# Two-layer transformer: causal attention, routed experts and a ternary MLP

A Trainium2 kernel in raw Bass, and a series of changes to it. Each change is traced through the code, then its result is given.

The kernel runs as a list of stages; in each, SP, Pool, ACT, DVE and PE have their own instruction stream, and `begin` and `end` hold the five together through `stage_done`. Inside a stage every hand-over is a counted semaphore, and a DVE result that the next DVE instruction needs is waited for as well. fp32 operands of the large products are split into a high and a low float32r part, in most of them ACT copying the high part and DVE subtracting to get the low one. Attention works one head per step: PE fills four causal row tiles of `s_ps` in `ORDER`, DVE takes the negated maxima, ACT applies Exp, Pool normalises, and PE transposes and multiplies by V while projections for later groups run as `jobs`. The expert stage streams weight chunks through two raw slots, gathers token rows by indirect DMA, and alternates `up` and `down` products on PE.

## The inputs

The reference program's inputs, by name, type and shape:

~~~text
L0_attn_x: float32 [4, 512, 512]
L0_attn_Wq: float32 [512, 512]
L0_attn_bq: float32 [512]
L0_attn_Wk: float32 [512, 128]
L0_attn_bk: float32 [128]
L0_attn_Wv: float32 [512, 128]
L0_attn_bv: float32 [128]
L0_attn_Wo: float32 [128, 512]
L0_attn_bo: float32 [512]
L0_ffn_w_gate: float32 [512, 8]
L0_ffn_w1: float32 [8, 512, 1024]
L0_ffn_w3: float32 [8, 512, 1024]
L0_ffn_w2: float32 [8, 1024, 512]
L1_attn_w_qkv: float32 [512, 1536]
L1_attn_w_out: float32 [512, 512]
L1_ffn_w_fc: float32 [1280, 512]
L1_ffn_w_proj: float32 [512, 1280]
~~~

## The kernel

This version passes the check below. Parts that the changes do not touch are left out, as marked.

~~~python
from contextlib import ExitStack
import concourse.bass as bass
from concourse import mybir
F32 = mybir.dt.float32
F32R = mybir.dt.float32r
BF16 = mybir.dt.bfloat16
I32 = mybir.dt.int32
ACT = mybir.ActivationFunctionType
ALU = mybir.AluOpType
AX = mybir.AxisListType.X
P = 128
BATCH, SEQ, D = 4, 512, 512
TOKENS = BATCH * SEQ
KC = D // P
RT = SEQ // P
NT = TOKENS // P
HD = 32
EXPERTS, TOPK, INNER = 8, 2, 1024
SOFTCAP = 30.0
HID = 1280
HM = HID // P
EPS = 1e-5
NEG = -1e30
SLOTS = 256
TILES = (TOPK * TOKENS + EXPERTS * (SLOTS - 1)) // SLOTS
NSLOT = TILES * SLOTS
SC = NSLOT // P
CH = 4
CW = INNER // CH
CSUB = CW // P
UPW = KC * CW
CHW = 2 * UPW + CSUB * D
def chain(eng, sem, start):
    count = [0]
    def link(ins):
        count[0] += 1
        ins.then_inc(sem, 1)
        eng.wait_ge(sem, start + count[0])
    return link
def repeat(eng, n, body):
    body(0, True)
    with eng.Fori(1, n) as i:
        body(i, False)
def one(ap, i, pattern):
    return ap[bass.ds(i, 1)].rearrange(pattern)
def build(nc, x, wq, bq, wk, bk, wv, bv, wo, bo, w_gate, w1, w3, w2, w_qkv, w_out, w_fc, w_proj, cos, sin, out):
    ctx = ExitStack()
    def dram(name, shape, dt=F32):
        return nc.dram_tensor(name, shape, dt).ap()
    xn_d = dram("xn_d", (TOKENS, D))
    xt0_d = [dram(f"xt0_{s}", (BATCH, P, KC * SEQ)) for s in ("hi", "lo")]
    xt1_d = [dram(f"xt1_{s}", (BATCH, P, KC * SEQ)) for s in ("hi", "lo")]
    r0_d = dram("r0_d", (TOKENS, D))
    r1_d = dram("r1_d", (TOKENS, D))
    slot_tok_d = dram("slot_tok_d", (NSLOT, 1))
    y_d = dram("y_d", (NSLOT, D))
    def sb(stack, name, shape, dt=F32, side="left"):
        return stack.enter_context(nc.sbuf_tensor(name, shape, dt, side=side))
    def ps(stack, name, shape, dt=F32):
        return stack.enter_context(nc.psum_tensor(name, shape, dt))
    def sem(name):
        return ctx.enter_context(nc.semaphore(name))
    stage_done = sem("stage_done")
    passed = sem("passed")
    def settle(eng):
        eng.sem_inc(passed, 1)
    def end(eng):
        eng.drain().then_inc(stage_done, 1)
    def begin(eng, k):
        if k:
            eng.wait_ge(stage_done, 5 * k)
    ident = sb(ctx, "ident", [P, P])
    ident_b = sb(ctx, "ident_b", [P, P], BF16)
    mask_b = sb(ctx, "mask_b", [P, P], BF16)
    before_b = sb(ctx, "before_b", [P, P], BF16)
# ... lines 76 to 86 left out
    def prepare_stage():
# ... lines 88 to 92 left out
        low = sb(st, "below", [P, KC, HID])
        sums = sb(st, "abs_sums", [P, 2, HM])
        tot = sb(st, "abs_tot", [P, 2])
        mean = sb(st, "abs_mean", [P, 2])
# ... lines 97 to 106 left out
        flat = [fc[:].rearrange("p a b -> p (a b)"), pr[:].rearrange("p a b -> p (a b)")]
        flatb = [fcb[:].rearrange("p a b -> p (a b)"), prb[:].rearrange("p a b -> p (a b)")]
        lowf = low[:].rearrange("p a b -> p (a b)")
        def sp(eng):
            eng.dma_start(fc[:], w_fc.rearrange("(n p) d -> p n d", p=P)).then_inc(loaded, 16)
            eng.dma_start(pr[:], w_proj.rearrange("(n p) h -> p n h", p=P)).then_inc(loaded, 16)
        def pool(eng):
# ... lines 114 to 126 left out
            for m in range(2):
                link(eng.tensor_scalar(lowf, flat[m], thr[:, m, 1:2], None, ALU.is_lt))
                link(eng.tensor_scalar(flat[m], flat[m], thr[:, m, 0:1], None, ALU.is_gt))
                link(eng.tensor_tensor(flatb[m], flat[m], lowf, ALU.subtract))
        def act(eng):
            eng.wait_ge(loaded, 32)
            for m in range(2):
                for n in range(HM):
                    part = flat[m][:, n * D:(n + 1) * D]
                    last = nc.scalar.activation(flatb[m][:, n * D:(n + 1) * D], part, ACT.Abs, accum_out=sums[:, m, n:n + 1])
            last.then_inc(abs_done, 1)
            for k in range(HM):
                eng.wait_ge(tern_t, k + 1)
                nc.scalar.copy(fcT[:, :, k * P:(k + 1) * P], tp_ps[k % 2][:]).then_inc(tern_copied, 1)
            for k in range(HM):
                eng.wait_ge(tern_t, HM + k + 1)
                nc.scalar.copy(projT[:, k, :], tp_ps[k % 2][:].rearrange("p a b -> p (a b)")).then_inc(tern_copied, 1)
        def dve(eng):
            eng.wait_ge(abs_done, 1)
            eng.tensor_reduce(tot[:], sums[:], AX, ALU.add).then_inc(tot_done, 1)
            eng.wait_ge(sum_done, 1)
            eng.tensor_scalar(mean[:], tot_ps[:], 1.0 / (HID * D), 1e-5, ALU.mult, ALU.max).then_inc(thr_done, 1)
            eng.wait_ge(thr_done, 1)
            eng.tensor_copy(fc_scale[:], mean[:, 0:1])
            eng.tensor_copy(proj_scale[:], mean[:, 1:2])
            eng.tensor_scalar(thr[:, :, 0], mean[:], 0.7, None, ALU.mult).then_inc(thr_done, 1)
            eng.tensor_scalar(thr[:, :, 1], mean[:], -0.7, None, ALU.mult).then_inc(thr_done, 1)
        def pe(eng):
            eng.wait_ge(const_done, 10)
# ... lines 156 to 167 left out
    LN_STEPS = 8
    def norm_buffers(stack, name):
        return dict(stats=sb(stack, name + "_stats", [P, RT, 6]), mv=sb(stack, name + "_mv", [P, RT, 2]),
                    var=sb(stack, name + "_var", [P, RT]), rstd=sb(stack, name + "_rstd", [P, RT]),
                    tmp=sb(stack, name + "_tmp", [P, RT]))
    def layer_norm(dve, src, ln, step, start, sqrt_done, sqrt_value):
        stats, mv, var, rstd, tmp = (ln[n] for n in ("stats", "mv", "var", "rstd", "tmp"))
        link = chain(dve, step, start)
        for t in range(RT):
            last = dve.bn_stats(stats[:, t, :], src[:, t, :])
        link(last)
        settle(dve)
        for t in range(RT):
            last = dve.bn_aggr(mv[:, t, :], stats[:, t, :])
        link(last)
        link(dve.tensor_scalar(var[:], mv[:, :, 1], EPS, None, ALU.add))
        dve.wait_ge(sqrt_done, sqrt_value)
        link(dve.reciprocal(rstd[:], rstd[:]))
        link(dve.tensor_tensor(tmp[:], rstd[:], rstd[:], ALU.mult))
        link(dve.tensor_tensor(tmp[:], tmp[:], var[:], ALU.mult))
        link(dve.tensor_scalar(tmp[:], tmp[:], -0.5, 1.5, ALU.mult, ALU.add))
        link(dve.tensor_tensor(rstd[:], rstd[:], tmp[:], ALU.mult))
    def normed(dve, src, dst, ln):
        for t in range(RT):
            last = dve.tensor_scalar(dst[:, t, :], src[:, t, :], ln["mv"][:, t, 0:1], ln["rstd"][:, t:t + 1],
                                     ALU.subtract, ALU.mult)
        return last
    routing = ExitStack()
    logits = sb(routing, "logits", [P, NT, EXPERTS])
    def norm_stage():
# ... lines 198 to 221 left out
        def pool(eng):
            def turn(b, first):
                eng.dma_start(xin[:], one(x_b, b, "a p t d -> (a p) t d")).then_inc(x_in, 16)
                eng.wait_ge(xn_ready, b + 1)
            repeat(eng, BATCH, turn)
        def sp(eng):
            eng.dma_start(wg[:], w_gate.rearrange("(k p) e -> p k e", p=P)).then_inc(wg_in, 16)
            def turn(b, first):
                eng.wait_ge(xn_ready, b + 1)
                eng.dma_start(one(xn_b, b, "a p t d -> (a p) t d"), xn[:]).then_inc(xn_stored, 16)
                eng.wait_ge(xtl_done, KC * b + KC)
                for s, t in enumerate((xth, xtl)):
                    eng.dma_start(one(xt0_d[s], b, "a p n -> (a p) n"),
                                  t[:].bitcast(F32).rearrange("p k n -> p (k n)")).then_inc(xt_stored, 16)
            repeat(eng, BATCH, turn)
            eng.wait_ge(xn_stored, 16 * BATCH)
            eng.wait_ge(xt_stored, 32 * BATCH)
        def act(eng):
            def turn(b, first):
# ... lines 241 to 251 left out
                nc.scalar.copy(logits[:].rearrange("p t e -> p (t e)")[:, bass.ds(b * (RT * EXPERTS), RT * EXPERTS)],
                               lg_ps[:]).then_inc(lg_copied, 1)
            repeat(eng, BATCH, turn)
        def dve(eng):
# ... lines 256 to 261 left out
            eng.tensor_tensor(wgl[:, :, 0:EXPERTS], wg[:], wgh[:, :, 0:EXPERTS].bitcast(F32),
                              ALU.subtract).then_inc(wg_split, 1)
            def turn(b, first):
                eng.wait_ge(x_in, 16 * b + 16)
# ... lines 266 to 272 left out
                for k in range(KC):
                    eng.wait_ge(xth_done, KC * b + k + 1)
                    eng.tensor_tensor(xtl[:, k, :], xt_ps[:, k, :], xth[:, k, :].bitcast(F32),
                                      ALU.subtract).then_inc(xtl_done, 1)
            repeat(eng, BATCH, turn)
        def pe(eng):
            eng.wait_ge(wg_split, 2)
            def turn(b, first):
# ... lines 281 to 289 left out
                for k in range(KC):
                    eng.wait_ge(xtl_done, KC * b + k + 1)
                    for w, v in ((wgh, xth), (wgh, xtl), (wgl, xth)):
                        last = eng.matmul(lgT_ps[:], w[:, k, :], v[:, k, :], start=(k == 0 and w is wgh and v is xth),
                                          stop=(k == KC - 1 and w is wgl))
                last.then_inc(lgT_done, 1)
                eng.wait_ge(lgT_copied, b + 1)
                if not first:
                    eng.wait_ge(lg_copied, b)
                    settle(eng)
                for t in range(RT):
                    last = eng.transpose(lg_ps[:, t * EXPERTS:(t + 1) * EXPERTS], lgT[:, t * P:(t + 1) * P],
                                         ident[0:EXPERTS, 0:EXPERTS])
                last.then_inc(lg_done, 1)
            repeat(eng, BATCH, turn)
        return dict(sp=sp, pool=pool, act=act, dve=dve, pe=pe)
    def route_stage():
        st = ExitStack()
        shape = [P, NT, EXPERTS]
# ... lines 309 to 360 left out
        def act(eng):
            nc.scalar.activation(probs[:], logits[:], ACT.Tanh, scale=1.0 / SOFTCAP).then_inc(tanh_done, 1)
            eng.wait_ge(exp_ready, 1)
            nc.scalar.activation(probs[:], work[:], ACT.Exp, scale=SOFTCAP).then_inc(exp_done0, 1)
        def pe(eng):
            eng.wait_ge(ahead_done, 1)
            flat = ahead[:].rearrange("p t e -> p (t e)")
            eng.matmul(rank_ps[:], before_b[:], chosen[:].rearrange("p t e -> p (t e)"), start=True, stop=False)
            eng.matmul(rank_ps[:], ones_b[:], flat[:, 0:NT * EXPERTS], start=False, stop=True)
            eng.matmul(count_ps[:], ones_b[:], flat[:, NT * EXPERTS:], start=True, stop=True).then_inc(rank_done, 1)
            eng.wait_ge(table_in, 16)
            eng.transpose(table_ps[:], table[:], ident[0:SC, 0:SC]).then_inc(table_t, 1)
        def dve(eng):
            link = chain(eng, r_step, 0)
            def over_e(ap):
                return ap.unsqueeze(2).to_broadcast(shape)
            eng.wait_ge(tanh_done, 1)
            link(eng.tensor_reduce(row[:], probs[:], AX, ALU.max))
            eng.tensor_tensor(work[:], probs[:], over_e(row[:]), ALU.subtract).then_inc(exp_ready, 1)
            eng.wait_ge(exp_done0, 1)
            link(eng.tensor_reduce(row[:], probs[:], AX, ALU.add))
# ... lines 382 to 403 left out
            for e in range(1, EXPERTS):
                link(eng.tensor_tensor(upto[:, e:e + 1], upto[:, e - 1:e], ntile[:, e:e + 1], ALU.add))
            link(eng.tensor_tensor(base[:], upto[:], ntile[:], ALU.subtract))
            link(eng.tensor_scalar(base[:], base[:], float(SLOTS), None, ALU.mult))
            link(eng.tensor_tensor(work[:], rank_ps[:].rearrange("p (t e) -> p t e", e=EXPERTS),
                                   base[:].unsqueeze(1).to_broadcast(shape), ALU.add))
            for k in range(TOPK):
                link(eng.tensor_tensor(picked[k][:], picked[k][:], work[:], ALU.mult))
                link(eng.tensor_reduce(slot_f[:, k, :], picked[k][:], AX, ALU.add))
            eng.tensor_copy(slot[:], slot_f[:]).then_inc(slot_done, 1)
# ... lines 414 to 421 left out
    def expert_stage():
        st = ExitStack()
        raw = sb(st, "w_raw", [P, 2, CHW])
        whi = sb(st, "w_hi", [P, CH, CHW], F32R)
        wlo = sb(st, "w_lo", [P, CH, CHW], F32R)
        xg = sb(st, "x_rows", [P, 2, D])
        xidx = sb(st, "x_idx", [P, 2], I32)
        xth = sb(st, "xs_hi", [P, KC, SLOTS], F32R)
        xtl = sb(st, "xs_lo", [P, KC, SLOTS], F32R)
        sg = sb(st, "silu", [P, 2, CSUB * SLOTS])
        hh = sb(st, "h", [P, 2, CSUB * SLOTS])
        hhi = sb(st, "h_hi", [P, 2, CSUB * SLOTS], F32R)
        hlo = sb(st, "h_lo", [P, 2, CSUB * SLOTS], F32R)
        ysb = sb(st, "y_rows", [P, 2, D])
        up_ps = [[ps(st, f"up{w}_{q}", [P, CSUB * SLOTS]) for w in (1, 3)] for q in range(2)]
        y_ps = ps(st, "y_ps", [P, 2, D])
        x_ps = ps(st, "x_ps", [P, KC, SLOTS])
        st.close()
        w_in = [sem(f"w_in{r}") for r in range(2)]
        whi_done, wlo_done = sem("whi_done"), sem("wlo_done")
        idx_done, x_in, xs_t, xsh_done, xsl_done = (sem(n) for n in ("xidx_done", "xrows_in", "xs_t", "xsh_done", "xsl_done"))
        up_done, silu_done, gated, h_hi_done, h_done = (sem(n) for n in ("up_done", "silu_done", "gated", "h_hi_done", "h_done"))
        used, y_copied, y_stored = (sem(n) for n in ("chunk_used", "y_copied", "y_stored"))
        w1_c = w1.rearrange("e (k p) i -> e p k i", p=P)
# ... lines 446 to 448 left out
        def sp(eng):
            def turn(i, first):
                e = eng.value_load(tile_expert[0:1, bass.ds(i, 1)], min_val=0, max_val=EXPERTS - 1)
                for c in range(CH):
                    r = c % 2
                    if not first or c >= 2:
                        eng.wait_ge(wlo_done, CH * i + c - 1)
                    for n, w in enumerate((w1_c, w3_c)):
                        eng.dma_start(raw[:, r, n * UPW:(n + 1) * UPW].rearrange("p (k j) -> p k j", k=KC),
                                      one(w, e, "a p k i -> (a p) k i")[:, :, c * CW:(c + 1) * CW]).then_inc(w_in[r], 16)
                    eng.dma_start(raw[:, r, 2 * UPW:CHW].rearrange("p (s d) -> p s d", s=CSUB),
                                  one(w2_c, e, "a c p s d -> (a c) p s d")[c]).then_inc(w_in[r], 16)
            repeat(eng, TILES, turn)
        def pool(eng):
            def turn(i, first):
                if not first:
                    eng.wait_ge(xs_t, i)
                eng.tensor_copy(xidx[:], slot_token[:, bass.ds(2 * i, 2)]).then_inc(idx_done, 1)
                eng.wait_ge(idx_done, i + 1)
                settle(eng)
                for h in range(2):
                    eng.indirect_dma_start(out=xg[:, h, :], out_offset=None, in_=xn_d,
                                           in_offset=bass.IndirectOffsetOnAxis(ap=xidx[:, h:h + 1], axis=0)
                                           ).then_inc(x_in, 16)
                eng.wait_ge(x_in, 32 * i + 32)
            repeat(eng, TILES, turn)
        def act(eng):
            def split(i, c):
                g, s, r = CH * i + c, c % CH, c % 2
                eng.wait_ge(w_in[r], 48 * (2 * i + c // 2 + 1))
                if not (isinstance(g, int) and g < CH):
                    eng.wait_ge(used, g - CH + 1)
                nc.scalar.copy(whi[:, s, :], raw[:, r, :]).then_inc(whi_done, 1)
            def xs_hi(i):
                eng.wait_ge(xs_t, i + 1)
                nc.scalar.copy(xth[:], x_ps[:]).then_inc(xsh_done, 1)
            def turn(i, first, last=False):
                for c in range(CH):
# ... lines 487 to 490 left out
                    if not (first and c < 2):
                        eng.wait_ge(gated, g - 1)
                    nc.scalar.activation(sg[:, c % 2, :], up_ps[c % 2][0][:], ACT.Silu).then_inc(silu_done, 1)
                    if c == 0 and not first:
                        y_rows(i - 1, first=False)
                    if not (last and c >= 2):
                        split(i, c + 2)
            def y_rows(i, first):
                eng.wait_ge(used, CH * i + CH)
                nc.scalar.copy(ysb[:], y_ps[:]).then_inc(y_copied, 1)
                eng.wait_ge(y_copied, i + 1)
                eng.dma_start(one(y_t, i, "a p h d -> (a p) h d"), ysb[:]).then_inc(y_stored, 16)
# ... lines 503 to 513 left out
        def dve(eng):
            def split(i, c):
                g, s, r = CH * i + c, c % CH, c % 2
                eng.wait_ge(whi_done, g + 1)
                eng.tensor_tensor(wlo[:, s, :], raw[:, r, :], whi[:, s, :].bitcast(F32), ALU.subtract).then_inc(wlo_done, 1)
            def xs_lo(i):
                eng.wait_ge(xsh_done, i + 1)
                eng.tensor_tensor(xtl[:], x_ps[:], xth[:].bitcast(F32), ALU.subtract).then_inc(xsl_done, 1)
            def turn(i, first, last=False):
                for c in range(CH):
                    g = CH * i + c
                    if c == CH - 1 and not last:
                        xs_lo(i + 1)
                    eng.wait_ge(silu_done, g + 1)
                    if not (first and c < 2):
                        eng.wait_ge(h_done, g - 1)
                    eng.tensor_tensor(hh[:, c % 2, :], sg[:, c % 2, :], up_ps[c % 2][1][:], ALU.mult).then_inc(gated, 1)
                    eng.wait_ge(gated, g + 1)
                    if not (first and c < 2):
                        eng.wait_ge(used, g - 1)
                    eng.tensor_copy(hhi[:, c % 2, :], hh[:, c % 2, :]).then_inc(h_hi_done, 1)
                    eng.wait_ge(h_hi_done, g + 1)
                    eng.tensor_tensor(hlo[:, c % 2, :], hh[:, c % 2, :], hhi[:, c % 2, :].bitcast(F32), ALU.subtract).then_inc(h_done, 1)
                    if not (last and c >= 2):
                        split(i, c + 2)
            split(0, 0)
            split(0, 1)
            xs_lo(0)
            turn(0, True)
            with eng.Fori(1, TILES - 1) as i:
                turn(i, False)
            turn(TILES - 1, False, last=True)
        def pe(eng):
            def rows_t(i, first):
                eng.wait_ge(x_in, 32 * i + 32)
                if not first:
                    eng.wait_ge(xsl_done, i)
                for k in range(KC):
                    for h in range(2):
                        last = eng.transpose(x_ps[:, k, h * P:(h + 1) * P], xg[:, h, k * P:(k + 1) * P], ident[:])
                last.then_inc(xs_t, 1)
            def up(i, c, first):
# ... lines 556 to 559 left out
                if not (first and c < 2):
                    eng.wait_ge(gated, g - 1)
                for n in range(2):
                    for j in range(CSUB):
                        step = 0
                        for k in range(KC):
                            at = slice(n * UPW + k * CW + j * P, n * UPW + k * CW + (j + 1) * P)
# ... lines 567 to 571 left out
            def down(i, c, first):
                g, q = CH * i + c, c % 2
                eng.wait_ge(h_done, g + 1)
                if c == 0 and not first:
                    eng.wait_ge(y_copied, i)
# ... lines 577 to 586 left out
            def turn(i, first, last=False):
                up(i, 1, first)
                down(i, 0, first)
                up(i, 2, first)
                down(i, 1, first)
                up(i, 3, first)
                if not last:
                    rows_t(i + 1, False)
                down(i, 2, first)
                if not last:
                    up(i + 1, 0, False)
                down(i, 3, first)
# ... lines 599 to 605 left out
    def mlp_stage():
# ... lines 607 to 624 left out
        r0_in, idx_done, yg_in = sem("r0_in"), sem("yidx_done"), sem("yg_in")
        yw_done, mixed = sem("yw_done"), sem("mixed")
        ln_step, sqrt_done, xn_ready = sem("ln1_step"), sem("ln1_sqrt_done"), sem("x1n_ready")
        xt_done, xth_done, xtl_done, xt_stored = (sem(n) for n in ("x1t_done", "x1th_done", "x1tl_done", "x1t_stored"))
# ... lines 629 to 634 left out
            def turn(b, first):
                if not first:
                    eng.wait_ge(res_done, b)
                eng.dma_start(x1[:], one(r0_b, b, "a p t d -> (a p) t d")).then_inc(r0_in, 16)
                eng.wait_ge(xtl_done, KC * b + KC)
                for s, t in enumerate((xth, xtl)):
                    eng.dma_start(one(xt1_d[s], b, "a p n -> (a p) n"),
                                  t[:].bitcast(F32).rearrange("p k n -> p (k n)")).then_inc(xt_stored, 16)
                eng.wait_ge(res_done, b + 1)
                eng.dma_start(one(r1_b, b, "a p t d -> (a p) t d"), res[:]).then_inc(res_stored, 16)
            repeat(eng, BATCH, turn)
            eng.wait_ge(xt_stored, 32 * BATCH)
            eng.wait_ge(res_stored, 16 * BATCH)
        def pool(eng):
            def turn(b, first):
                eng.tensor_copy(yidx[:], slot[:, :, bass.ds(RT * b, RT)]).then_inc(idx_done, 1)
                eng.wait_ge(idx_done, b + 1)
                if not first:
                    eng.wait_ge(mixed, 2 * b)
                    settle(eng)
                for k in range(TOPK):
                    for t in range(RT):
                        eng.indirect_dma_start(out=yg[:, k, t, :], out_offset=None, in_=y_d,
                                               in_offset=bass.IndirectOffsetOnAxis(ap=yidx[:, k, t:t + 1], axis=0)
                                               ).then_inc(yg_in, 16)
                for m in range(HM):
                    q = m % 2
                    eng.wait_ge(relu_done, HM * b + m + 1)
                    if not (first and m < 2):
                        eng.wait_ge(hlo_done, HM * b + m - 1)
                    eng.tensor_tensor(sq[:, q, :], relu[:, q, :], relu[:, q, :], ALU.mult).then_inc(sq_done, 1)
                eng.wait_ge(yg_in, 16 * TOPK * RT * (b + 1))
            repeat(eng, BATCH, turn)
        def act(eng):
            def turn(b, first):
# ... lines 670 to 676 left out
                for m in range(HM):
# ... lines 678 to 683 left out
                    eng.wait_ge(relu_done, g + 1)
                    nc.scalar.activation(hhi[:, q, :], relu[:, q, :], ACT.Square).then_inc(hhi_done, 1)
            repeat(eng, BATCH, turn)
        def dve(eng):
            def turn(b, first):
# ... lines 689 to 692 left out
                for k in range(TOPK):
                    for t in range(RT):
                        last = eng.scalar_tensor_tensor(x1[:, t, :], yg[:, k, t, :], yw[:, k, t:t + 1], x1[:, t, :],
                                                        ALU.mult, ALU.add)
                    last.then_inc(mixed, 1)
                    eng.wait_ge(mixed, 2 * b + k + 1)
                layer_norm(eng, x1, ln, ln_step, LN_STEPS * b, sqrt_done, b + 1)
                normed(eng, x1, xn, ln).then_inc(xn_ready, 1)
                if not first:
                    eng.wait_ge(xt_stored, 32 * b)
                for k in range(KC):
                    eng.wait_ge(xth_done, KC * b + k + 1)
                    eng.tensor_tensor(xtl[:, k, :], xt_ps[k % 2][:], xth[:, k, :].bitcast(F32),
                                      ALU.subtract).then_inc(xtl_done, 1)
                for m in range(HM):
                    q, g = m % 2, HM * b + m
                    eng.wait_ge(sq_done, g + 1)
                    eng.wait_ge(hhi_done, g + 1)
                    if not (first and m < 2):
                        eng.wait_ge(mlp_used, g - 1)
                    eng.tensor_tensor(hlo[:, q, :], sq[:, q, :], hhi[:, q, :].bitcast(F32), ALU.subtract).then_inc(hlo_done, 1)
                if not first:
                    eng.wait_ge(res_stored, 16 * b)
# ... lines 716 to 730 left out
                def hidden(m):
                    q, g = m % 2, HM * b + m
                    if not (first and m < 2):
                        eng.wait_ge(relu_done, g - 1)
                    for k in range(KC):
                        if m == 0:
                            eng.wait_ge(xtl_done, KC * b + k + 1)
                        for v in (xth, xtl):
                            last = eng.matmul(h_ps[q][:], fcT[:, k, m * P:(m + 1) * P], v[:, k, :],
                                              start=(k == 0 and v is xth), stop=(k == KC - 1 and v is xtl))
                    last.then_inc(hid_done, 1)
# ... lines 742 to 756 left out
    def rows(ap):
        return ap.rearrange("(k p) n -> p k n", p=P)
    def weights0_stage(W):
        st = ExitStack()
        G = 4
# ... lines 762 to 795 left out
                def halves(t):
                    flat = t[:].rearrange("p k n -> p (k n)") if len(t.shape) == 3 else t[:]
                    return flat.rearrange("p (h two i) -> p h two i", two=2, i=HD // 2)
# ... lines 799 to 805 left out
            def split(src, hi, lo):
                link(eng.tensor_copy(hi, src))
                link(eng.tensor_tensor(lo, src, hi.bitcast(F32), ALU.subtract))
# ... lines 809 to 818 left out
    def weights1_stage(W):
# ... lines 820 to 823 left out
        def sp(eng):
            eng.dma_start(raw[:, :, 0:3 * D], rows(w_qkv)).then_inc(w_in1, 16)
            eng.dma_start(raw[:, :, 3 * D:], rows(w_out)).then_inc(w_in1, 16)
        def act(eng):
            eng.wait_ge(w_in1, 32)
            for k in range(KC):
                nc.scalar.copy(W["hi"][:, k, :], raw[:, k, :]).then_inc(w_hi, 1)
        def dve(eng):
            for k in range(KC):
                eng.wait_ge(w_hi, k + 1)
                last = eng.tensor_tensor(W["lo"][:, k, :], raw[:, k, :], W["hi"][:, k, :].bitcast(F32), ALU.subtract)
            last.then_inc(w_lo, 1)
        return dict(sp=sp, act=act, dve=dve, pool=lambda e: None, pe=lambda e: None)
    WIDTH = [P * (i + 1) for i in range(RT)]
    ORDER = [3, 2, 0, 1]
    BANK_END = [0, 2, 2, 3]
    S_AT = [896, 1024, 512, 0]
    T_WIDTH = [SEQ - P * k for k in range(RT)]
    T_AT = [0, 512, 1024, 896]
    TRI = sum(WIDTH)
    def attention_stage(L, W, V_strip, groups, per_body, per_batch, rotated, xt_d, res_d, dst_d):
        NH = 4 * groups
        HB = 4 * per_body
        bodies = groups // per_body
        batches_per_body = per_body // per_batch if per_body >= per_batch else 1
        VW = P * per_batch
        XB = 2 if per_batch == 1 else 1
# ... lines 851 to 881 left out
        def jobs(s):
            out_ = []
            for back, parts in ((7, (0, 1)), (8, (2,)), (9, (3,))):
                g, left = divmod(s - back, 4)
                if left == 0 and 0 <= g < groups and (g + 1) % per_batch == 0:
                    out_ += [("out", g, t) for t in parts]
            g, j = s // 4 + 1, s % 4
            if 0 <= g < groups:
                fresh = g % per_batch == 0
                if rotated:
                    out_ += {0: [], 1: [("qA", g, 0), ("qB", g, 0)], 2: [("kA", g, 0), ("kB", g, 0)],
                             3: [("v", g, t) for t in range(RT)]}[j]
                else:
                    out_ += {0: [("q", g, 0)], 1: [("k", g, 0)], 2: [("v", g, 0), ("v", g, 1)] if fresh else [],
                             3: [("v", g, 2), ("v", g, 3)] if fresh else []}[j]
            return out_
# ... lines 898 to 902 left out
        class At:
            def __init__(self, i=None):
                self.i = i
            def __call__(self, value, per_body_):
                return value if self.i is None else value + per_body_ * (self.i - 1)
            def heads(self, v):
                return self(v, HB)
            def tiles(self, v):
                return self(v, RT * HB)
            def groups(self, v, times=1):
                return self(v, times * per_body)
            def jobs(self, v):
                return self(v, uses)
            def batches(self, v, times=1):
                return self(v, times * batches_per_body)
        def run(eng, step):
            for s in range(-4, HB):
                step(eng, s, At())
            if bodies > 2:
                with eng.Fori(1, bodies - 1) as i:
                    for s in range(HB, 2 * HB):
                        step(eng, s, At(i))
            for s in range(HB * (bodies - 1), NH + 6):
                step(eng, s, At())
        def last_out(g):
            before = ("out", g // per_batch * per_batch - 1, RT - 1)
            return number.get(before)
        def pe_step(eng, s, at):
            if 0 <= s < NH:
                g, j = divmod(s, 4)
                if j == 0:
                    if rotated:
                        eng.wait_ge(ql_done, at.groups(2 * g + 2, 2))
                    else:
                        eng.wait_ge(pj_free, at.jobs(number[("k", g, 0)] + 1))
                if s:
                    eng.wait_ge(exp_done, at.tiles(RT * s))
                r = slice(HD * j, HD * (j + 1))
                for i in ORDER:
# ... lines 942 to 944 left out
                    eng.matmul(s_ps[:, S_AT[i] + i * P:S_AT[i] + (i + 1) * P], ident_b[:], mask_b[:],
                               start=False, stop=True).then_inc(s_done, 1)
            m = s - 1
            if 0 <= m < NH:
# ... lines 949 to 957 left out
            if 0 <= m < NH:
                g, j = divmod(m, 4)
                eng.wait_ge(tl_done, at.heads(m + 1))
                if j == 0 and g:
                    eng.wait_ge(ol_done, at.groups(g))
                if j % 2 == 0:
                    eng.wait_ge(vl_done, at.groups(2 * g + j // 2 + 1, 2))
                for k in range(RT):
                    o = o_ps[:, k * P:SEQ]
# ... lines 967 to 971 left out
            for job in jobs(s):
# ... lines 973 to 980 left out
                if what == "out":
                    eng.wait_ge(ol_done, at.groups(g + 1))
                    c = slice(t * P, (t + 1) * P)
                    terms = [(a[:, k, c], w_[:, k, :]) for k in range(per_batch)
# ... lines 985 to 1006 left out
        def strip(t, half):
            return t[:, :, 320 * half:320 * (half + 1)].rearrange("p k (j c) -> p k j c", j=2)[:, :, :, 0:HD]
        def v_of(g, half):
            c = (g % per_batch) * P + 2 * HD * half
            return vf[:, :, c:c + 2 * HD].rearrange("p k (j d) -> p k j d", j=2)
        def strips_due(s):
            if s % 2 == 0 and 0 <= s < NH:
                return s // 4, s % 4 // 2
        def scale_of(what):
            return HD ** -0.5 if what[0] == "q" else 1.0
        def act_step(eng, s, at):
            if 0 <= s < NH:
                q = s % 2
                if s >= 2:
                    eng.wait_ge(t_done, at.heads(s - 1))
                for n, i in enumerate(ORDER):
                    eng.wait_ge(max_done, at.tiles(RT * s + BANK_END[n] + 1))
                    c = slice(S_AT[i], S_AT[i] + WIDTH[i])
                    nc.scalar.activation(probs[:, q, c], s_ps[:, c], ACT.Exp, bias=nmax[:, q, i:i + 1],
                                         accum_out=rsum[:, q, i:i + 1]).then_inc(exp_done, 1)
            m = s - 1
            if 0 <= m < NH:
                eng.wait_ge(t_done, at.heads(m + 1))
                if m >= 2:
                    eng.wait_ge(pv_done, at.heads(m - 1))
                nc.scalar.copy(pth[:, m % 2, :], t_ps[:, 0:TRI]).then_inc(th_done, 1)
# ... lines 1033 to 1046 left out
            for job in jobs(s):
# ... lines 1048 to 1051 left out
                if what.endswith("B"):
                    eng.wait_ge(ro_done, at.groups(2 * g + (what[0] == "k") + 1, 2))
                else:
                    eng.wait_ge(pj_done, at.jobs(number[job] + 1))
                if g >= 2:
                    eng.wait_ge(s_done, at.tiles(RT * 4 * (g - 1)))
                nc.scalar.activation(dst[:, g % 2, :], rot[:] if rotated else pj[:], ACT.Copy,
                                     scale=scale_of(what)).then_inc(qh_done, 1)
        def dve_step(eng, s, at):
            if 0 <= s < NH:
                q = s % 2
                for n, i in enumerate(ORDER):
                    eng.wait_ge(s_done, at.tiles(RT * s + BANK_END[n] + 1))
                    eng.tensor_reduce(nmax[:, q, i:i + 1], s_ps[:, S_AT[i]:S_AT[i] + WIDTH[i]], AX, ALU.max,
                                      negate=True).then_inc(max_done, 1)
            m = s - 1
            if 0 <= m < NH:
                eng.wait_ge(th_done, at.heads(m + 1))
                if m >= 2:
                    eng.wait_ge(pv_done, at.heads(m - 1))
                eng.tensor_tensor(ptl[:, m % 2, :], t_ps[:, 0:TRI], pth[:, m % 2, :].bitcast(F32),
                                  ALU.subtract).then_inc(tl_done, 1)
            if 0 <= s < NH:
                eng.wait_ge(exp_done, at.tiles(RT * s + RT))
                eng.reciprocal(rinv[:, s % 2, :], rsum[:, s % 2, :]).then_inc(rinv_done, 1)
            if s % 4 == 2 and 0 <= s - 6 < NH:
                g = (s - 6) // 4
                eng.wait_ge(oh_done, at.groups(g + 1))
                eng.tensor_tensor(otl[:, g % per_batch, :], o_ps[:], oth[:, g % per_batch, :].bitcast(F32),
                                  ALU.subtract).then_inc(ol_done, 1)
            if strips_due(s):
                g, half = strips_due(s)
                eng.wait_ge(vh_done, at.groups(2 * g + half + 1, 2))
                eng.tensor_tensor(strip(vl, half), v_of(g, half), strip(vh, half).bitcast(F32),
                                  ALU.subtract).then_inc(vl_done, 1)
            for job in jobs(s):
                what, g, t = job
                u = number[job]
                b = g // per_batch
                if what == "v":
                    if g and t == 0:
                        eng.wait_ge(vl_done, at.groups(2 * g, 2))
                    eng.wait_ge(pj_done, at.jobs(u + 1))
                    eng.tensor_copy(vf[:, t, :], pj[:, 0:VW]).then_inc(pj_free, 1)
                elif what == "out":
                    eng.wait_ge(pj_done, at.jobs(u + 1))
                    eng.wait_ge(res_in[t % 2], at.batches(16 * (2 * b + t // 2 + 1), 32))
                    if b or t >= 2:
                        eng.wait_ge(stored[t % 2], at.batches(16 * (2 * b + t // 2), 32))
                    eng.tensor_tensor(osb[:, t % 2, :], pj[:], res[:, t % 2, :], ALU.add).then_inc(pj_free, 1)
                elif what.endswith("A"):
                    eng.wait_ge(pj_done, at.jobs(u + 1))
                    eng.tensor_tensor(ra[:], pj[:], W["cos"][:], ALU.mult).then_inc(pj_free, 1)
                else:
                    turn = 2 * g + (what[0] == "k") + 1
                    src = pj
                    if rotated:
                        eng.wait_ge(pj_done, at.jobs(u + 1))
                        eng.tensor_tensor(rb[:], pj[:], W["sin"][:], ALU.mult).then_inc(pj_free, 1)
                        eng.wait_ge(pj_free, at.jobs(u + 1))
                        eng.tensor_tensor(rot[:], ra[:], rb[:], ALU.add).then_inc(ro_done, 1)
                        src = rot
                        eng.wait_ge(ro_done, at.groups(turn, 2))
                    hi, lo = (qh, ql) if what[0] == "q" else (kh, kl)
                    eng.wait_ge(qh_done, at.groups(turn, 2))
                    ins = eng.scalar_tensor_tensor(lo[:, g % 2, :], src[:], scale_of(what), hi[:, g % 2, :].bitcast(F32),
                                                   ALU.mult, ALU.subtract)
                    ins.then_inc(ql_done if rotated else pj_free, 1)
        def pool_step(eng, s, at):
            if 0 <= s < NH:
                eng.wait_ge(rinv_done, at.heads(s + 1))
                settle(eng)
                for i in ORDER:
                    c = slice(S_AT[i], S_AT[i] + WIDTH[i])
                    last = eng.tensor_scalar(probs[:, s % 2, c], probs[:, s % 2, c], rinv[:, s % 2, i:i + 1], None, ALU.mult)
                last.then_inc(norm_done, 1)
        res_t = res_d.rearrange("(t p) d -> t p d", p=P)
        dst_t = dst_d.rearrange("(t p) d -> t p d", p=P)
        def load_xt(eng, b, at):
            for t, src in ((xth, xt_d[0]), (xtl, xt_d[1])):
                eng.dma_start(t[:, b % XB].bitcast(F32).rearrange("p k n -> p (k n)"),
                              one(src, at.batches(b), "a p n -> (a p) n")).then_inc(xt_in[b % XB], 16)
        def load_res(eng, b, t, at):
            eng.dma_start(res[:, t % 2, :], one(res_t, at.batches(RT * b + t, RT), "a p d -> (a p) d")
                          ).then_inc(res_in[t % 2], 16)
        batches = groups // per_batch
        def sp_step(eng, s, at):
            for job in jobs(s):
# ... lines 1140 to 1152 left out
        def sp(eng):
            for b in range(XB):
                load_xt(eng, b, At())
            for t in range(2):
                load_res(eng, 0, t, At())
            run(eng, sp_step)
            for q in range(2):
                eng.wait_ge(stored[q], 16 * 2 * batches)
        return dict(sp=sp, pool=lambda e: run(e, pool_step), act=lambda e: run(e, act_step),
                    dve=lambda e: run(e, dve_step), pe=lambda e: run(e, pe_step))
    def strips(stack, L):
        return [sb(stack, f"v_strip_{s}_{L}", [P, RT, 640], F32R) for s in ("hi", "lo")]
    def with_zero_strips(stage, pair, done):
        def pool(eng):
            for t in pair:
                last = eng.memset(t[:].bitcast(F32), 0.0)
            last.then_inc(done, 1)
            eng.wait_ge(done, 1)
        return dict(stage, pool=pool)
# ... lines 1172 to 1204 left out
    def program(eng, name):
        for k, stage in enumerate(stages):
            begin(eng, k)
            stage[name](eng)
            if k + 1 < len(stages):
                end(eng)
    @block.sync
    def _(sp):
        program(sp, "sp")
    @block.gpsimd
    def _(pool):
        program(pool, "pool")
    @block.scalar
    def _(act):
        program(act, "act")
    @block.vector
    def _(dve):
        program(dve, "dve")
    @block.tensor
    def _(pe):
        program(pe, "pe")
    ctx.close()
NAMES = ["L0_attn_x", "L0_attn_Wq", "L0_attn_bq", "L0_attn_Wk", "L0_attn_bk", "L0_attn_Wv", "L0_attn_bv", "L0_attn_Wo",
         "L0_attn_bo", "L0_ffn_w_gate", "L0_ffn_w1", "L0_ffn_w3", "L0_ffn_w2", "L1_attn_w_qkv", "L1_attn_w_out",
         "L1_ffn_w_fc", "L1_ffn_w_proj"]
def kernel(**inputs):
# ... lines 1231 to 1235 left out
    angle = (np.arange(SEQ, dtype=np.float32)[None, :] * np.tile(inv_freq, P // (HD // 2))[:, None]).astype(np.float32)
    nc = bacc.Bacc("TRN2", target_bir_lowering=False, num_devices=1)
    arrays, args = {}, []
    for name in NAMES:
        a = np.ascontiguousarray(inputs[name])
        arrays[f"in_{name}"] = a
        args.append(nc.dram_tensor(f"in_{name}", a.shape, mybir.dt.from_np(a.dtype), kind="ExternalInput").ap())
    for name, a in (("cos", np.cos(angle)), ("sin", np.sin(angle))):
        arrays[f"in_{name}"] = a
        args.append(nc.dram_tensor(f"in_{name}", a.shape, F32, kind="ExternalInput").ap())
    args.append(nc.dram_tensor("out_0", (BATCH, SEQ, D), F32, kind="ExternalOutput").ap())
# ... lines 1247 to 1250 left out
~~~

## The check

Each version is built for the chip and then run in the instruction-level simulator with its race detector on. The run must end, and the outputs must be finite and agree with the reference within bounds. A version can fail by a data race (a PSUM bank conflict among them), a semaphore race, a deadlock, NaN or inf, wrong values, a read of memory that it has not written, or a refusal by the build. The simulator fills memory that was never written with NaN and refuses most reads of bytes that still belong to an earlier tile.

## Change 1, to the kernel above

~~~diff
--- before.py
+++ after.py
@@ -1089,8 +1089,6 @@
                 u = number[job]
                 b = g // per_batch
                 if what == "v":
-                    if g and t == 0:
-                        eng.wait_ge(vl_done, at.groups(2 * g, 2))
                     eng.wait_ge(pj_done, at.jobs(u + 1))
                     eng.tensor_copy(vf[:, t, :], pj[:, 0:VW]).then_inc(pj_free, 1)
                 elif what == "out":
~~~

The change removes the wait on vl_done that dve_step made before the first "v" copy of a later group into vf. Two things are to be checked: whether DVE's own subtractions into vl have finished reading vf before tensor_copy overwrites it, and whether every ACT read of vf for vh is ordered before that overwrite by vh_done.

By `strips_due`, step `s = 4g + 2` of `dve_step` subtracts half 1 of group `g`, reading `vf` through `v_of` and adding to `vl_done`. In the unrotated layer `jobs(s)` gives that same step `("v", g + 1, 0)` when group `g + 1` is fresh, and its `tensor_copy` rewrites all of `vf[:, 0, :]`. Between them stands only `pj_done`, a PE count. PE's own wait for `vl_done` at `2 * g + 2` belongs to head `4g + 2`, whose product with V comes in step `4g + 3` or later, behind the projection that PE makes in step `4g + 2`. The overwrite is not ordered behind the subtraction's completion, so `vf` races.

For ACT, DVE waits `vh_done` at `2 * g + half + 1`, which is `2 * g + 2` for half 1, ahead of that subtraction. The copy sits behind this wait in the same queue, so those reads are ordered.

The VectorE page of the Trainium skill draws an op's last input as consumed before the next op issues, but adds that an op that is not held starts earlier; either way the check's race rule is broken.

Verdict: it fails with a data race.

Result: the version failed with a data race.

~~~text
RaceCondition: Single-core race (core 0)
WRITE(v_l1) without proper synchronization with prior op READ(v_l1) which is DVE instruction #1056, but this WRITE is only synchronized with DVE instructions through #1055.
Prior Instruction I-4209 : DVE TensorTensor wait:S[vh_done_l1]>=8 out=[dt.float32r@v_strip_lo_l1_set+320:[[2560, 128], [640, 4], [160, 2], [1, 32]]] in=[dt.float32@v_l1_set+448:[[2048, 128], [512, 4], [1, 64]], dt.float32@v_strip_hi_l1_set+320:[[2560, 128], [640, 4], [160, 2], [1, 32]]] op=AluOpType.subtract  update:S[vl_done_l1]++1
Current Instruction I-4211 : DVE TensorCopy wait:S[pj_done_l1]>=15 out=[dt.float32@v_l1_set:[[2048, 128], [1, 512]]] in=[dt.float32@pj_l1_set:[[512, 128], [1, 512]]]  update:S[pj_free_l1]++1
~~~

## Change 2, to the kernel above

~~~diff
--- before.py
+++ after.py
@@ -41,6 +41,8 @@
     body(0, True)
     with eng.Fori(1, n) as i:
         body(i, False)
+def settle(eng, sem):
+    eng.wait_ge(sem, 1)
 def one(ap, i, pattern):
     return ap[bass.ds(i, 1)].rearrange(pattern)
 def build(nc, x, wq, bq, wk, bk, wv, bv, wo, bo, w_gate, w1, w3, w2, w_qkv, w_out, w_fc, w_proj, cos, sin, out):
@@ -61,9 +63,6 @@
     def sem(name):
         return ctx.enter_context(nc.semaphore(name))
     stage_done = sem("stage_done")
-    passed = sem("passed")
-    def settle(eng):
-        eng.sem_inc(passed, 1)
     def end(eng):
         eng.drain().then_inc(stage_done, 1)
     def begin(eng, k):
@@ -133,7 +132,7 @@
             for m in range(2):
                 for n in range(HM):
                     part = flat[m][:, n * D:(n + 1) * D]
-                    last = nc.scalar.activation(flatb[m][:, n * D:(n + 1) * D], part, ACT.Abs, accum_out=sums[:, m, n:n + 1])
+                    last = nc.scalar.activation(lowf[:, n * D:(n + 1) * D], part, ACT.Abs, accum_out=sums[:, m, n:n + 1])
             last.then_inc(abs_done, 1)
             for k in range(HM):
                 eng.wait_ge(tern_t, k + 1)
@@ -176,7 +175,7 @@
         for t in range(RT):
             last = dve.bn_stats(stats[:, t, :], src[:, t, :])
         link(last)
-        settle(dve)
+        settle(dve, step)
         for t in range(RT):
             last = dve.bn_aggr(mv[:, t, :], stats[:, t, :])
         link(last)
@@ -296,7 +295,7 @@
                 eng.wait_ge(lgT_copied, b + 1)
                 if not first:
                     eng.wait_ge(lg_copied, b)
-                    settle(eng)
+                    settle(eng, lg_copied)
                 for t in range(RT):
                     last = eng.transpose(lg_ps[:, t * EXPERTS:(t + 1) * EXPERTS], lgT[:, t * P:(t + 1) * P],
                                          ident[0:EXPERTS, 0:EXPERTS])
@@ -429,7 +428,7 @@
         xth = sb(st, "xs_hi", [P, KC, SLOTS], F32R)
         xtl = sb(st, "xs_lo", [P, KC, SLOTS], F32R)
         sg = sb(st, "silu", [P, 2, CSUB * SLOTS])
-        hh = sb(st, "h", [P, 2, CSUB * SLOTS])
+        hh = sb(st, "h", [P, CSUB * SLOTS])
         hhi = sb(st, "h_hi", [P, 2, CSUB * SLOTS], F32R)
         hlo = sb(st, "h_lo", [P, 2, CSUB * SLOTS], F32R)
         ysb = sb(st, "y_rows", [P, 2, D])
@@ -465,7 +464,7 @@
                     eng.wait_ge(xs_t, i)
                 eng.tensor_copy(xidx[:], slot_token[:, bass.ds(2 * i, 2)]).then_inc(idx_done, 1)
                 eng.wait_ge(idx_done, i + 1)
-                settle(eng)
+                settle(eng, idx_done)
                 for h in range(2):
                     eng.indirect_dma_start(out=xg[:, h, :], out_offset=None, in_=xn_d,
                                            in_offset=bass.IndirectOffsetOnAxis(ap=xidx[:, h:h + 1], axis=0)
@@ -525,15 +524,13 @@
                     if c == CH - 1 and not last:
                         xs_lo(i + 1)
                     eng.wait_ge(silu_done, g + 1)
-                    if not (first and c < 2):
-                        eng.wait_ge(h_done, g - 1)
-                    eng.tensor_tensor(hh[:, c % 2, :], sg[:, c % 2, :], up_ps[c % 2][1][:], ALU.mult).then_inc(gated, 1)
+                    eng.tensor_tensor(hh[:], sg[:, c % 2, :], up_ps[c % 2][1][:], ALU.mult).then_inc(gated, 1)
                     eng.wait_ge(gated, g + 1)
                     if not (first and c < 2):
                         eng.wait_ge(used, g - 1)
-                    eng.tensor_copy(hhi[:, c % 2, :], hh[:, c % 2, :]).then_inc(h_hi_done, 1)
+                    eng.tensor_copy(hhi[:, c % 2, :], hh[:]).then_inc(h_hi_done, 1)
                     eng.wait_ge(h_hi_done, g + 1)
-                    eng.tensor_tensor(hlo[:, c % 2, :], hh[:, c % 2, :], hhi[:, c % 2, :].bitcast(F32), ALU.subtract).then_inc(h_done, 1)
+                    eng.tensor_tensor(hlo[:, c % 2, :], hh[:], hhi[:, c % 2, :].bitcast(F32), ALU.subtract).then_inc(h_done, 1)
                     if not (last and c >= 2):
                         split(i, c + 2)
             split(0, 0)
@@ -651,7 +648,7 @@
                 eng.wait_ge(idx_done, b + 1)
                 if not first:
                     eng.wait_ge(mixed, 2 * b)
-                    settle(eng)
+                    settle(eng, mixed)
                 for k in range(TOPK):
                     for t in range(RT):
                         eng.indirect_dma_start(out=yg[:, k, t, :], out_offset=None, in_=y_d,
@@ -836,7 +833,6 @@
         return dict(sp=sp, act=act, dve=dve, pool=lambda e: None, pe=lambda e: None)
     WIDTH = [P * (i + 1) for i in range(RT)]
     ORDER = [3, 2, 0, 1]
-    BANK_END = [0, 2, 2, 3]
     S_AT = [896, 1024, 512, 0]
     T_WIDTH = [SEQ - P * k for k in range(RT)]
     T_AT = [0, 512, 1024, 896]
@@ -1020,7 +1016,7 @@
                 if s >= 2:
                     eng.wait_ge(t_done, at.heads(s - 1))
                 for n, i in enumerate(ORDER):
-                    eng.wait_ge(max_done, at.tiles(RT * s + BANK_END[n] + 1))
+                    eng.wait_ge(max_done, at.tiles(RT * s + n + 1))
                     c = slice(S_AT[i], S_AT[i] + WIDTH[i])
                     nc.scalar.activation(probs[:, q, c], s_ps[:, c], ACT.Exp, bias=nmax[:, q, i:i + 1],
                                          accum_out=rsum[:, q, i:i + 1]).then_inc(exp_done, 1)
@@ -1061,7 +1057,7 @@
             if 0 <= s < NH:
                 q = s % 2
                 for n, i in enumerate(ORDER):
-                    eng.wait_ge(s_done, at.tiles(RT * s + BANK_END[n] + 1))
+                    eng.wait_ge(s_done, at.tiles(RT * s + n + 1))
                     eng.tensor_reduce(nmax[:, q, i:i + 1], s_ps[:, S_AT[i]:S_AT[i] + WIDTH[i]], AX, ALU.max,
                                       negate=True).then_inc(max_done, 1)
             m = s - 1
@@ -1089,8 +1085,6 @@
                 u = number[job]
                 b = g // per_batch
                 if what == "v":
-                    if g and t == 0:
-                        eng.wait_ge(vl_done, at.groups(2 * g, 2))
                     eng.wait_ge(pj_done, at.jobs(u + 1))
                     eng.tensor_copy(vf[:, t, :], pj[:, 0:VW]).then_inc(pj_free, 1)
                 elif what == "out":
@@ -1120,7 +1114,7 @@
         def pool_step(eng, s, at):
             if 0 <= s < NH:
                 eng.wait_ge(rinv_done, at.heads(s + 1))
-                settle(eng)
+                settle(eng, rinv_done)
                 for i in ORDER:
                     c = slice(S_AT[i], S_AT[i] + WIDTH[i])
                     last = eng.tensor_scalar(probs[:, s % 2, c], probs[:, s % 2, c], rinv[:, s % 2, i:i + 1], None, ALU.mult)
~~~

The change redefines settle as a wait, sends the Abs output to lowf, makes hh single-buffered, replaces BANK_END by per-tile counts and drops a vl_done wait. Two things are to be checked: whether the instructions after each settle stay ordered behind the producers they depend on, and whether DVE's reductions of s_ps never share a PSUM bank with a concurrent PE write.

Each new `settle` waits for 1 on a semaphore that a line above it already waited on to at least 1: `step` through `link`, `lg_copied` at `b` past the first turn, `idx_done` at `i + 1`, `mixed` at `2 * b`, `rinv_done` at `s + 1`. Those lines keep the order.

In `s_ps`, tiles 2 (columns 512 to 895) and 0 (896 to 1023) share a bank, and DVE now reads tile 2 after two `s_done` increments, while PE may write tile 0. That is a fault, but it lies in attention, and `prepare_stage`, which by its name comes first, runs ahead of it under `stage_done`.

There ACT's Abs loop issues 2 × 10 activations. Those for `m = 1` write the same ten slices `lowf[:, n * D:(n + 1) * D]` as those for `m = 0`; `flatb[m]` had been two tiles. The loop holds no wait, and only its last instruction increments `abs_done`, so the second write of slice 0 is unordered against the first: a data race. A chip would lose nothing, since only `sums` is kept and `ALU.is_lt` rewrites `lowf` before `ALU.subtract` reads it.

Verdict: it fails with a data race.

Result: the version failed with a data race.

~~~text
RaceCondition: Single-core race (core 0)
WRITE(below) without proper synchronization with prior op WRITE(below) which is Activation instruction #1, but this WRITE is only synchronized with Activation instructions through #0.
Prior Instruction I-1244 : ACT Activation wait:S[tern_loaded]>=32 out=[dt.float32@below_set:[[5120, 128], [1, 512]], dt.float32@abs_sums_set:[[20, 128], [1, 1]]] in=[dt.float32@fc_raw_set:[[5120, 128], [1, 512]], 0, 1, 0] func=ActivationFunctionType.Abs 
Current Instruction I-1254 : ACT Activation out=[dt.float32@below_set:[[5120, 128], [1, 512]], dt.float32@abs_sums_set+10:[[20, 128], [1, 1]]] in=[dt.float32@proj_raw_set:[[5120, 128], [1, 512]], 0, 1, 0] func=ActivationFunctionType.Abs 
~~~

## Change 3, to the kernel above

~~~diff
--- before.py
+++ after.py
@@ -1061,7 +1061,7 @@
             if 0 <= s < NH:
                 q = s % 2
                 for n, i in enumerate(ORDER):
-                    eng.wait_ge(s_done, at.tiles(RT * s + BANK_END[n] + 1))
+                    eng.wait_ge(s_done, at.tiles(RT * s + n + 1))
                     eng.tensor_reduce(nmax[:, q, i:i + 1], s_ps[:, S_AT[i]:S_AT[i] + WIDTH[i]], AX, ALU.max,
                                       negate=True).then_inc(max_done, 1)
             m = s - 1
@@ -1089,8 +1089,6 @@
                 u = number[job]
                 b = g // per_batch
                 if what == "v":
-                    if g and t == 0:
-                        eng.wait_ge(vl_done, at.groups(2 * g, 2))
                     eng.wait_ge(pj_done, at.jobs(u + 1))
                     eng.tensor_copy(vf[:, t, :], pj[:, 0:VW]).then_inc(pj_free, 1)
                 elif what == "out":
@@ -1120,7 +1118,6 @@
         def pool_step(eng, s, at):
             if 0 <= s < NH:
                 eng.wait_ge(rinv_done, at.heads(s + 1))
-                settle(eng)
                 for i in ORDER:
                     c = slice(S_AT[i], S_AT[i] + WIDTH[i])
                     last = eng.tensor_scalar(probs[:, s % 2, c], probs[:, s % 2, c], rinv[:, s % 2, i:i + 1], None, ALU.mult)
~~~

The change makes dve_step wait on s_done per row tile, removes its vl_done wait before the copies into vf, and removes settle from pool_step. Two things are to be checked: whether no tensor_reduce reads a bank of s_ps that PE is still writing, and whether the rinv_done wait alone orders every tensor_scalar in pool_step after the writes of probs and rinv.

PE fills the row tiles in `ORDER = [3, 2, 0, 1]` and each tile's mask matmul adds one to `s_done`. By `S_AT` and `WIDTH`, tile 2 covers columns 512 to 895 and tile 0 columns 896 to 1023, both in the second 512-column bank. At `n = 1` DVE now waits for `RT * s + 2`, which reports tiles 3 and 2 only. PE goes on to tile 0, whose mask matmul writes `s_ps[:, 896:1024]` on all 128 partitions, while the `tensor_reduce` reads 512 to 895. The `exp_done` wait stands before PE's loop, so for head 0 at `s = 0` already a PE write and a DVE read use one bank unordered: a bank conflict.

In `pool_step`, `rinv_done` comes from the `reciprocal`, which waits `exp_done` for `RT * s + RT`, all four Exps. The four `tensor_scalar` queue behind that wait, so `probs` and `rinv` are written.

The dropped `vl_done` wait is a second fault: in the unrotated layer a fresh group's copy into `vf` is unordered behind DVE's subtraction. Copies for `g >= 1` begin at step 3 at the earliest, after head 0's conflict.

Verdict: it fails with a data race.

Result: the version failed with a data race.

~~~text
PsumBankConflict: PSUM bank conflict (core 0): DVE READ(s_ps_l0) and the earlier PE WRITE(s_ps_l0) both use PSUM bank 1, partitions 0-31, and nothing orders them: the earlier instruction is PE instruction #337 and engine DVE is only synchronized with PE instructions through #333. Two engines may not access one 2048-byte PSUM bank within the same 32-partition quadrant at the same time, reads included and whether or not their bytes overlap (here partitions 0-127 on PE and 0-127 on DVE): the bank is one single-ported RAM per partition and the hardware does not arbitrate. On trn2 the NEFF runs to completion and NRT reports TRAINIUM_NC_ERROR_TYPE_PSUM_COLLISION (NRT_EXEC_COMPLETED_WITH_ERR, code 1004), a colliding read can return corrupted data and a colliding Activation or DVE write is mostly dropped; measured for every pairing of a PE write, an Activation read or write and a DVE read or write in one block, clean across quadrants and across banks. Order the two with a semaphore wait, or put them on different banks. (neuron-cc's scheduler fences such pairs, in a pass concourse does not run; Tile serializes the accesses to each PSUM bank.)
[cut]
~~~
